# A change to a kernel

A Trainium2 kernel in Tile. Each change is traced through the code before it is run; then its result is given, and at the end why.

## The inputs

The reference program's inputs, by name, type and shape:

~~~text
L0_attn_hidden_states: float32 [2, 1024, 256]
L0_attn_Wqkv_w: float32 [4096, 256]
L0_attn_Wqkv_b: float32 [4096]
L0_attn_lambda_q1: float32 [128]
L0_attn_lambda_k1: float32 [128]
L0_attn_lambda_q2: float32 [128]
L0_attn_lambda_k2: float32 [128]
L0_attn_subln_w: float32 [256]
L0_attn_out_w: float32 [256, 2048]
L0_attn_out_b: float32 [256]
L0_ffn_W1: float32 [1024, 256]
L0_ffn_W2: float32 [256, 1024]
L0_ffn_W3: float32 [1024, 256]
L1_attn_Wq: float32 [256, 256]
L1_attn_bq: float32 [256]
L1_attn_Wk: float32 [256, 256]
L1_attn_bk: float32 [256]
L1_attn_Wv: float32 [256, 256]
L1_attn_bv: float32 [256]
L1_attn_Wo: float32 [256, 256]
L1_attn_bo: float32 [256]
L1_ffn_w12: float32 [8, 256, 256]
L1_ffn_w3: float32 [8, 256, 128]
L1_ffn_router_w: float32 [8, 256]
L1_ffn_expert_bias: float32 [8]
L1_ffn_sw1: float32 [1024, 256]
L1_ffn_sw2: float32 [1024, 256]
L1_ffn_sw3: float32 [256, 1024]
~~~

## The kernel

This version passes the check below. Parts that the changes do not touch are left out, as marked.

~~~python
import math
from collections import deque
from contextlib import ExitStack
from functools import partial
import concourse.bass as bass
import concourse.tile as tile
from concourse import mybir
from concourse.masks import make_identity
from concourse._compat import with_exitstack
F32 = mybir.dt.float32
F32R = mybir.dt.float32r
U32 = mybir.dt.uint32
BF16 = mybir.dt.bfloat16
AF = mybir.ActivationFunctionType
ALU = mybir.AluOpType
AX = mybir.AxisListType
PSUM = bass.MemoryType.PSUM
P = 128
B, S, D = 2, 1024, 256
NT = B * S
NCH = NT // P
NB = NT // 512
CB = S // P
EPS = 1e-5
NEG = -1.0e30
G = 4
HD = 128
LAMBDA_INIT = 0.8 - 0.6 * math.exp(-0.3 * 1)
QSCALE = HD ** -0.5
FF = 1024
NF = FF // P
NH, DH = 16, 16
NTL = 2
RD = 4 * DH
RS = 126
RM = RS + 2
HQ = 4
E = 8
NS = 2 * NT // P + E - 1
def spread(main, *others):
    n = len(main)
    done = [0] * len(others)
    for i, step in enumerate(main):
        step()
        for j, o in enumerate(others):
            want = (i + 1) * len(o) // n
            while done[j] < want:
                o[done[j]]()
                done[j] += 1
@with_exitstack
def block_kernel(ctx: ExitStack, tc: tile.TileContext, t: dict, out: bass.AP):
    nc = tc.nc
    const = ctx.enter_context(tc.tile_pool(name="const", bufs=1))
    xpool = ctx.enter_context(tc.tile_pool(name="xpool", bufs=1))
    xtp = ctx.enter_context(tc.tile_pool(name="xtp", bufs=4))
    small = ctx.enter_context(tc.tile_pool(name="small", bufs=4))
    wf = ctx.enter_context(tc.tile_pool(name="wf", bufs=1))
    psum = {}
    def banks(stack, name, wide, tags):
        pool = stack.enter_context(tc.tile_pool(name=name, bufs=1, space=PSUM))
        psum.update(pool=pool, wide=wide, bank=(8 - 2 * wide) // len(tags))
        psum.update(tags=tags, next=0)
    def ps_wide(name):
        return psum["pool"].tile([P, 2, 512], F32, tag="s", name=name, bufs=psum["wide"])
    def ps_bank(name, tag=None):
        if tag is None:
            tag = psum["tags"][psum["next"] % len(psum["tags"])]
            psum["next"] += 1
        return psum["pool"].tile([P, 512], F32, tag=tag, name=name, bufs=psum["bank"])
    xs = [xpool.tile([P, D], F32, tag=f"x{c}", name=f"x{c}") for c in range(NCH)]
    def load_x(chunks):
        for c in chunks:
            nc.sync.dma_start(out=xs[c], in_=t["x"][c * P : (c + 1) * P, :])
    load_x(range(4))
    ctx.enter_context(tc.manual_schedule(engines={mybir.EngineType.PE}))
    ident = const.tile([P, P], F32, tag="ident", name="ident")
    make_identity(nc, ident)
    mask_qk = const.tile([P, P], F32, tag="mask_qk", name="mask_qk")
    nc.gpsimd.memset(mask_qk, 0.0)
    nc.gpsimd.affine_select(
        out=mask_qk, in_=mask_qk, compare_op=ALU.is_ge, fill=NEG, base=0,
        pattern=[[-1, P]], channel_multiplier=1,
    )
    mask_kq = const.tile([P, P], F32, tag="mask_kq", name="mask_kq")
    nc.gpsimd.memset(mask_kq, 0.0)
    nc.gpsimd.affine_select(
        out=mask_kq, in_=mask_kq, compare_op=ALU.is_ge, fill=NEG, base=0,
        pattern=[[1, P]], channel_multiplier=-1,
    )
    neg_half = const.tile([P, 2], F32, tag="neg_half", name="neg_half")
    nc.gpsimd.memset(neg_half, -0.5)
    def load(pool, shape, src, name, tag=None, bufs=None):
        w = pool.tile(shape, F32, tag=tag or name, name=name, bufs=bufs)
        nc.sync.dma_start(out=w, in_=src)
        return w
    def rsqrt(dst, src, scale, n):
        nc.gpsimd.tensor_scalar(dst, src, scale, EPS, ALU.mult, ALU.add)
        nc.gpsimd.tensor_tensor(dst, dst, neg_half[:, :n], ALU.pow)
    def layernorm(xc, dst=None):
        st = small.tile([P, 6], F32, tag="ln_st", name="ln_st")
        nc.vector.bn_stats(st, xc)
        mv = small.tile([P, 2], F32, tag="ln_mv", name="ln_mv")
        nc.vector.bn_aggr(mv, st)
        rs = small.tile([P, 1], F32, tag="ln_rs", name="ln_rs")
        rsqrt(rs, mv[:, 1:2], 1.0, 1)
        nc.vector.tensor_scalar(
            xc if dst is None else dst, xc, mv[:, 0:1], rs, ALU.subtract, ALU.mult
        )
    def transposed(blk):
        xt = xtp.tile([P, 2, 512], F32, tag="xt", name=f"xt{blk}")
        pt = ps_wide("pxt")
        for kc in range(2):
            for c in range(4):
                nc.tensor.transpose(
                    pt[:, kc, c * P : (c + 1) * P],
                    xs[blk * 4 + c][:, kc * P : (kc + 1) * P],
# ... lines 117 to 121 left out
    def project(dst, w, cols, xt):
        for kc in range(2):
            nc.tensor.matmul(
                dst, lhsT=w[:, kc, cols], rhs=xt[:, kc, :], start=kc == 0, stop=kc == 1
            )
    l0 = ExitStack()
    banks(l0, "ps0", 2, ["po", "m"])
    wgp = l0.enter_context(tc.tile_pool(name="wgp", bufs=2))
    l0c = l0.enter_context(tc.tile_pool(name="l0c", bufs=1))
    qkv = l0.enter_context(tc.tile_pool(name="qkv", bufs=2))
    wk = l0.enter_context(tc.tile_pool(name="wk", bufs=2))
    def load_group(g, queue=nc.sync):
        wg = wgp.tile([P, 2, 1024], F32, tag="wg", name=f"wg{g}")
        queue.dma_start(out=wg, in_=t["wqkv"][g])
        return wg
# ... lines 137 to 148 left out
    bqs = l0c.tile([P, 16], F32, tag="bqs", name="bqs")
    nc.vector.tensor_scalar(bqs, bqk[:, :16], QSCALE, None, ALU.mult)
    lprod = l0c.tile([P, 2, HD], F32, tag="lprod", name="lprod")
    nc.vector.tensor_tensor(lprod, lam4[:, 0:2, :], lam4[:, 2:4, :], ALU.mult)
    lsum = l0c.tile([P, 2], F32, tag="lsum", name="lsum")
    nc.vector.tensor_reduce(lsum, lprod, AX.X, ALU.add)
    lexp = l0c.tile([P, 2], F32, tag="lexp", name="lexp")
    nc.scalar.activation(lexp, lsum, AF.Exp)
    neglam = l0c.tile([P, 1], F32, tag="neglam", name="neglam")
# ... lines 158 to 167 left out
    def hadamard_w2():
        raw = qkv.tile([P, NF, D], F32, tag="w", name="w2raw")
        nc.sync.dma_start(out=raw, in_=t["w2"].rearrange("(c p) n -> p c n", p=P))
        tmp = qkv.tile([P, NF, D], F32, tag="w", name="w2tmp")
        dst = wf.tile([P, NF, D], F32, tag="wc", name="w2h")
        def step(f2):
            pw = ps_bank("pw2", "m")
            for i in range(2):
                nc.tensor.matmul(
                    pw[:, i * D : (i + 1) * D], lhsT=had, rhs=raw[:, 2 * f2 + i, :],
                    start=True, stop=True,
                )
            nc.scalar.copy(
                tmp[:, 2 * f2 : 2 * f2 + 2, :].rearrange("p c n -> p (c n)"), pw
            )
            if f2 == NF // 2 - 1:
                butterflies()
        def butterflies():
            src, to = tmp, dst
            for h in (1, 2, 4):
                sv = src.rearrange("p (a two h) n -> p a two (h n)", two=2, h=h)
                tv = to.rearrange("p (a two h) n -> p a two (h n)", two=2, h=h)
                nc.gpsimd.tensor_tensor(tv[:, :, 0], sv[:, :, 0], sv[:, :, 1], ALU.add)
                nc.gpsimd.tensor_tensor(tv[:, :, 1], sv[:, :, 0], sv[:, :, 1], ALU.subtract)
                src, to = to, src
        return dst, [partial(step, f2) for f2 in range(NF // 2)]
    def l0_block(g, b):
        blk = dict(g=g, b=b, q=[[None, None], [None, None]], k=[None, None], v=[None, None])
        def q_step(n, hh, m):
            if m == 0:
                blk["q"][n][hh] = qkv.tile(
                    [P, 2, 512], F32, tag=f"q{n}", name=f"q{g}{b}{n}{hh}", bufs=(4, 2)[n]
                )
            i = 2 * hh + m
            pq = ps_bank("pq", "m")
            project(pq, wgs[g], bass.ts(i, P), xts[2 * b + n])
            nc.scalar.activation(
                blk["q"][n][hh][:, m, :], pq, AF.Identity,
                bias=bqs[:, 4 * g + i : 4 * g + i + 1], scale=QSCALE,
            )
        def k_step(n, m):
            if m == 0:
                blk["k"][n] = qkv.tile([P, 2, 512], F32, tag=f"k{n}", name=f"k{g}{b}{n}", bufs=2 - n)
            pk = ps_bank("pk", "m")
            project(pk, wgs[g], bass.ds(512 + m * P, P), xts[2 * b + n])
            j = 16 + 2 * g + m
            nc.vector.tensor_scalar(
                blk["k"][n][:, m, :], pk, bqk[:, j : j + 1], None, ALU.add
            )
        def v_step(n, half):
            if half == 0:
                blk["v"][n] = qkv.tile([P, 4, D], F32, tag=f"v{n}", name=f"v{g}{b}{n}", bufs=2 - n)
            pv = ps_bank("pv", "m").rearrange("p (i n) -> p i n", i=2)
            for i in range(2):
                for kc in range(2):
                    nc.tensor.matmul(
                        pv[:, i, :], lhsT=xts[2 * b + n][:, kc, bass.ts(2 * half + i, P)],
                        rhs=wgs[g][:, kc, 768:1024], start=kc == 0, stop=kc == 1,
# ... lines 226 to 230 left out
        def half(n):
            return [
                partial(q_step, n, 0, 0), partial(k_step, n, 0), partial(q_step, n, 0, 1),
                partial(k_step, n, 1), partial(v_step, n, 0), partial(q_step, n, 1, 0),
                partial(q_step, n, 1, 1), partial(v_step, n, 1),
            ]
        blk["steps"] = [half(0), half(1)]
        return blk
    def l0_step(blk, qi, hh, pair):
# ... lines 240 to 243 left out
        ssum = small.tile([P, 2], F32, tag="ssum", name="ssum")
        def scores(m):
            sc = ps_wide("sc")
            scf = sc.rearrange("p a n -> p (a n)")
            for k0 in range(0, w, 512):
                k1 = min(k0 + 512, w)
                nc.tensor.matmul(
                    scf[:, k0:k1], lhsT=blk["q"][n][hh][:, m, bass.ts(qi % 4, P)],
                    rhs=blk["k"][k0 // 512][:, m, : k1 - k0], start=True, stop=True,
                )
            nc.vector.tensor_tensor(
                scf[:, w - P : w], scf[:, w - P : w], mask_qk, ALU.add
            )
            nm = small.tile([P, 1], F32, tag="nm", name="nm")
            nc.vector.tensor_reduce(nm, scf[:, :w], AX.X, ALU.max, negate=True)
            e = wk.tile([P, S], F32, tag=f"e{m}", name=f"e{m}", bufs=3 - m)
            nc.scalar.activation(
# ... lines 261 to 263 left out
            if m == 1:
                es = hold["e"]
                rr = small.tile([P, 2], F32, tag="rr", name="rr")
                nc.vector.reciprocal(rr, ssum)
                cf = small.tile([P, 1], F32, tag="cf", name="cf")
# ... lines 269 to 275 left out
        def turn(half):
# ... lines 277 to 280 left out
            if half == 0:
                hold["pT"] = wk.tile([P, S], F32, tag="pT", name="pT")
# ... lines 283 to 285 left out
            for i in range(i1):
                nc.tensor.transpose(pt[:, bass.ts(i, P)], p[:, bass.ts(k0 + i, P)], ident)
            if half == 0:
                nc.scalar.copy(pT[:, : i1 * P], pt[:, : i1 * P])
            else:
                nc.vector.tensor_copy(pT[:, 512 : 512 + i1 * P], pt[:, : i1 * P])
        def values():
            if hh == 0:
                pair["po"] = ps_bank("po", "po")
            po = pair["po"]
            for kc in range(qi + 1):
                nc.tensor.matmul(
                    po[:, hh * D : (hh + 1) * D], lhsT=hold["pT"][:, bass.ts(kc, P)],
                    rhs=blk["v"][kc // 4][:, kc % 4, :], start=kc == 0, stop=kc == qi,
                )
            if hh == 1:
                norm()
        def norm():
            po, r1 = pair["po"], pair["r1"]
            ss = small.tile([P, 2], F32, tag="ss", name="ss")
            sq = wk.tile([P, D], F32, tag="sq", name="sq", bufs=1)
# ... lines 307 to 311 left out
            rs = small.tile([P, 2], F32, tag="rs", name="rs")
            rsqrt(rs, ss, 1.0 / D, 2)
            nc.gpsimd.tensor_tensor(rs, rs, r1, ALU.mult)
            on = pair["on"] = wk.tile([P, 4, P], F32, tag="on", name="on")
# ... lines 316 to 321 left out
    def l0_out(blk, qi, pair):
        g, c = blk["g"], blk["b"] * CB + qi
        def turn():
            pt = ps_bank("pot", "m")
            for i in range(4):
                nc.tensor.transpose(pt[:, bass.ts(i, P)], pair["on"][:, i, :], ident)
            oT = pair["oT"] = wk.tile([P, 4, P], F32, tag="oT", name="oT")
            nc.scalar.copy(oT.rearrange("p c n -> p (c n)"), pt)
        def product():
            py = ps_bank("py", "m")
            for i in range(4):
                nc.tensor.matmul(
                    py[:, :D], lhsT=pair["oT"][:, i, :], rhs=outw[:, 4 * g + i, :],
                    start=i == 0, stop=i == 3,
                )
            nc.vector.tensor_tensor(xs[c], xs[c], py[:, :D], ALU.add)
            if g == G - 1:
                layernorm(xs[c])
        return turn, product
    def gated(sgs, hT, wa, cols_a, wb, cols_b, xt):
        def step(f):
            pg = ps_wide("pg")
            project(pg[:, 0, :], wa, cols_a(f), xt)
            project(pg[:, 1, :], wb, cols_b(f), xt)
            sg = sgs()
            nc.scalar.activation(sg, pg[:, 0, :], AF.Sigmoid)
            nc.vector.tensor_tensor(sg, sg, pg[:, 0, :], ALU.mult)
            nc.vector.tensor_tensor(hT(f), sg, pg[:, 1, :], ALU.mult)
        return [partial(step, f) for f in range(NF)]
    def f0_down(blk, hT):
        def step(c):
            po = ps_bank("pd")
            for f in range(NF):
                nc.tensor.matmul(
                    po[:, :D], lhsT=hT(f)[:, bass.ts(c, P)], rhs=w2h[:, f, :],
                    start=f == 0, stop=f == NF - 1,
                )
            xc = xs[4 * blk + c]
            nc.vector.tensor_tensor(xc, xc, po[:, :D], ALU.add)
            layernorm(xc)
        return [partial(step, c) for c in range(4)]
    blocks = [l0_block(g, b) for g in range(G) for b in range(B)]
    def turn_x(blk):
        xts[blk] = transposed(blk)
        for c in range(4 * blk, 4 * blk + 4):
            nc.gpsimd.tensor_tensor(xs[c], xs[c], outb, ALU.add)
# ... lines 368 to 370 left out
    turn_x(1)
    fill = deque()
    for i, blk in enumerate(blocks):
        fill.extend(blk["steps"][1])
        if i + 1 < len(blocks):
            fill.extend(blocks[i + 1]["steps"][0])
    flow = deque()
    outs = deque()
# ... lines 379 to 395 left out
            scores(1)
        values()
        if product:
            product()
        if ended:
            outs.append(ended)
    for i, blk in enumerate(blocks):
        g, b = blk["g"], blk["b"]
        if b == 0 and g + 1 < G:
            wgs.append(load_group(g + 1))
        if i == 0:
            w2h, hadamard = hadamard_w2()
        for qi in range(CB):
            if i == 0 and qi == 3:
                turn_x(2)
            if i == 0 and qi == 6:
                turn_x(3)
            pair = {"r1": small.tile([P, 2], F32, tag="r1", name="r1", bufs=6)}
            for hh in range(2):
                scores, turn, values = l0_step(blk, qi, hh, pair)
                if i == 1 and hadamard:
                    hadamard.pop(0)()
                l0_round(scores, fill)
                flow.append((turn, values, l0_out(blk, qi, pair) if hh else None))
    xt = transposed(0)
    h0 = [qkv.tile([P, NF // 2, 512], F32, tag="w", name=f"h0{i}") for i in range(2)]
    f0 = deque(
        gated(
            lambda: wk.tile([P, S], F32, tag="e1", name="sg")[:, :512],
            lambda f: h0[f // 4][:, f % 4, :], w1, lambda f: bass.ts(f, P),
            w3, lambda f: bass.ts(f, P), xt,
        )
    )
    while flow:
        l0_round(None, f0)
    flow.extend([(lambda half: None, lambda: None, None)] * 4)
    while outs:
        l0_round(None, f0)
    while f0:
        f0.popleft()()
    for step in f0_down(0, lambda f: h0[f // 4][:, f % 4, :]):
        step()
    l0.close()
    wl = ctx.enter_context(tc.tile_pool(name="wl", bufs=1))
    wq = load(wl, [P, 2, D], t["wq"].rearrange("(k p) f -> p k f", p=P), "wq")
    wkk = load(wl, [P, 2, D], t["wk"].rearrange("(k p) f -> p k f", p=P), "wkk")
    wv = load(wl, [P, 2, D], t["wv"].rearrange("(k p) f -> p k f", p=P), "wv")
    wo = load(wl, [P, 2, D], t["wo"].rearrange("(k p) f -> p k f", p=P), "wo")
    bq1 = load(wl, [P, NTL], t["bq1"], "bq1")
    bk1 = load(wl, [P, NTL], t["bk1"], "bk1")
    slope = load(wl, [P, 1], t["slope"], "slope")
    sgn = load(wl, [P, 2], t["sgn"], "sgn")
    bv1 = load(wl, [P, D], t["bv1"].partition_broadcast(P), "bv1")
    bo1 = load(wl, [P, D], t["bo1"].partition_broadcast(P), "bo1")
    wr = load(wl, [P, 2, E], t["wr"].rearrange("(k p) e -> p k e", p=P), "wr")
    be = load(wl, [P, E], t["be"].partition_broadcast(P), "be")
    big = ctx.enter_context(tc.tile_pool(name="big", bufs=1))
    def hidden(i):
        return big.tile([P, NF, 512], F32, tag=f"big{i % 3}", name="hidden")
    banks(ctx, "ps1", 3, ["po", "m"])
    rt = ctx.enter_context(tc.tile_pool(name="rt", bufs=1))
    chosen = rt.tile([P, 2, NCH, E], F32, tag="chosen", name="chosen")
    used = rt.tile([P, NCH, E], F32, tag="used", name="used")
    share = rt.tile([P, 2, NCH], F32, tag="share", name="share")
    slot = rt.tile([P, 2, NCH], U32, tag="slot", name="slot")
    wrow = rt.tile([P, NS], U32, tag="wrow", name="wrow")
    ones = rt.tile([P, P], F32, tag="ones", name="ones")
    nc.gpsimd.memset(ones, 1.0)
    earlier = rt.tile([P, P], F32, tag="earlier", name="earlier")
    nc.gpsimd.affine_select(
        out=earlier, in_=ones, compare_op=ALU.is_ge, fill=0.0, base=-1,
        pattern=[[1, P]], channel_multiplier=-1,
    )
    steps = rt.tile([P, NS], F32, tag="steps", name="steps")
    nc.gpsimd.iota(
        steps, pattern=[[P, NS]], base=0, channel_multiplier=0,
        allow_small_or_imprecise_dtypes=True,
    )
    lane = rt.tile([P, 1], F32, tag="lane", name="lane")
    nc.gpsimd.iota(
        lane, pattern=[[0, 1]], base=0, channel_multiplier=1,
        allow_small_or_imprecise_dtypes=True,
    )
    mid = ExitStack()
    l1c = mid.enter_context(tc.tile_pool(name="l1c", bufs=1))
    w1p = mid.enter_context(tc.tile_pool(name="w1p", bufs=2))
    identb = l1c.tile([P, P], BF16, tag="identb", name="identb")
    nc.vector.tensor_copy(identb, ident)
    maskb = l1c.tile([P, 2, P], BF16, tag="maskb", name="maskb")
    nc.vector.tensor_copy(maskb[:, 0, :], mask_qk)
    nc.vector.tensor_copy(maskb[:, 1, :], mask_kq)
    va = l1c.tile([P, CB, NH, 32], F32, tag="va", name="va")
    nc.gpsimd.memset(va, 0.0)
    nc.gpsimd.memset(va[:, :, :, DH : DH + 1], 1.0)
    al = l1c.tile([P, S], F32, tag="al", name="al")
    nc.gpsimd.iota(
        al, pattern=[[1, S]], base=-(S - 1), channel_multiplier=0,
        allow_small_or_imprecise_dtypes=True,
    )
    nc.gpsimd.tensor_scalar(al, al, slope, None, ALU.mult)
    alh = w1p.tile([P, S], F32R, tag="pe", name="alh", bufs=5)
    nc.scalar.activation(alh, al, AF.Identity, scale=sgn[:, 0:1])
    nc.gpsimd.tensor_scalar(al, al, sgn[:, 1:2], None, ALU.mult)
    nc.gpsimd.tensor_tensor(al.bitcast(F32R), al, alh.bitcast(F32), ALU.add)
    xg = tc.dram_tile([NS * P, D], F32, name="xg")
    yg = tc.dram_tile([NS * P, D], F32, name="yg")
    zero = l1c.tile([P, D], F32, tag="zero", name="zero")
    nc.gpsimd.memset(zero, 0.0)
    cleared = [
        nc.sync.dma_start(out=xg[j * P : (j + 1) * P, :], in_=zero) for j in range(NS)
    ]
    def temp(name):
        return w1p.tile([P, 2, 512], F32, tag="pe", name=name, bufs=5)
    def half_temp():
        return temp("sg")[:, 0, :]
    def f0_gated(blk, to):
        xt = transposed(blk)
        hT = hidden(blk - 1)
        to.append(lambda f: hT[:, f, :])
        return gated(
            half_temp, to[-1],
            w1, lambda f: bass.ts(f, P), w3, lambda f: bass.ts(f, P), xt,
        )
    def l1_begin(b, xt2):
        def turn(n):
            xt2.append(transposed(2 * b + n))
            for c in range(4 * n, 4 * n + 4):
                nc.gpsimd.tensor_tensor(xs[b * CB + c], xs[b * CB + c], bo1, ALU.add)
        return [partial(turn, n) for n in range(2)]
    NQ = NH // HQ
    def l1_values(xt2):
        def step(n):
            pv = ps_wide("pv1").rearrange("p a (b n) -> p (a b) n", b=2)
            for c in range(4):
                for kc in range(2):
                    nc.tensor.matmul(
                        pv[:, c, :], lhsT=xt2[n][:, kc, bass.ts(c, P)],
                        rhs=wv[:, kc, :], start=kc == 0, stop=kc == 1,
                    )
            for c in range(4):
                nc.vector.tensor_tensor(
                    va[:, 4 * n + c, :, :DH],
                    pv[:, c, :].rearrange("p (h e) -> p h e", e=DH),
                    bv1.rearrange("p (h e) -> p h e", e=DH),
                    ALU.add,
                )
        return [partial(step, n) for n in range(2)]
    def l1_project(tl, xt2, qk):
        def side(i, n):
            w, bias = ((wq, bq1), (wkk, bk1))[i]
            if n == 0:
                qk.append(w1p.tile([P, 2, S], F32R, tag=f"hl{i}", name=f"hl{i}", bufs=1))
            hi, lo = (qk[i][:, e, n * 512 : (n + 1) * 512] for e in range(2))
            pq = ps_bank("pq1", "m")
            project(pq, w, bass.ts(tl, P), xt2[n])
            nc.scalar.activation(hi, pq, AF.Identity, bias=bias[:, tl : tl + 1])
            nc.vector.scalar_tensor_tensor(
                lo, pq, bias[:, tl : tl + 1], hi.bitcast(F32), ALU.add, ALU.subtract
            )
        return [partial(side, i, n) for i in range(2) for n in range(2)]
    parts = [None] * 4
    def l1_parts(i):
        pool = big if i else l1c
        parts[i] = pool.tile([P, 2, 2, S], F32R, tag=f"big{i - 1}", name=f"qk{i}")
        for e in range(2):
            for r, v in ((RD, 1.0 - e), (RD + 32, 1.0 * e)):
                nc.gpsimd.memset(parts[i][r : r + 32, e, :, :].bitcast(F32), v)
    def l1_stack(u, qk):
        def pair(p):
            q, k = (a.bitcast(F32) for a in qk)
            to_ = parts[2 * (u % 2) + p].bitcast(F32)
            rows = []
            for j in range(2):
                n = HQ * (u % NQ) + 2 * p + j
                rows.append(slice(DH * (n % 8), DH * (n % 8) + DH))
                nc.sync.dma_start(out=to_[:32, 1, j, :], in_=k[rows[j]])
                nc.sync.dma_start(out=to_[RD : RD + 2, 1, j, :], in_=al[2 * n : 2 * n + 2])
            nc.gpsimd.tensor_copy(
                to_[32:64, 1, :, :].bitcast(F32R), to_[:32, 1, :, :].bitcast(F32R)
            )
            for j in range(2):
                for i in range(2):
                    nc.sync.dma_start(
                        out=to_[32 * i : 32 * i + 32, 0, j, :],
                        in_=q[rows[j], i : i + 1].to_broadcast([DH, 2, S]),
                    )
        return [partial(pair, p) for p in range(2)]
    def l1_maxima(u):
        mx = small.tile([P, CB, HQ], F32, tag="mx", name="mx", bufs=2)
        mp = small.tile([P, 2, 2, 2, 2, 4], F32, tag="mp", name="mp", bufs=2)
        def chunk(qi, k0, p, halves):
            w = (qi + 1) * P
            k1 = min(k0 + 512, w)
            sc = ps_wide("sm")
            st = parts[2 * (u % 2) + p]
            for j in range(2):
                nc.tensor.matmul(
                    sc[:, j, : k1 - k0], lhsT=st[:RS, 0, j, bass.ts(qi, P)],
                    rhs=st[:RS, 1, j, k0:k1], start=True, stop=k1 < w,
                )
                if k1 == w:
                    nc.tensor.matmul(
                        sc[:, j, k1 - k0 - P : k1 - k0], lhsT=identb, rhs=maskb[:, 0, :],
                        start=False, stop=True,
                    )
            to = mx[:, qi, 2 * p : 2 * p + 2]
            if w > 512:
                to = small.tile([P, 2], F32, tag=f"mx{k0}", name="mxp")
                halves.append(to)
            nc.vector.tensor_reduce(
                to.unsqueeze(2), sc[:, :, : k1 - k0], AX.X, ALU.max, negate=True
            )
            if len(halves) == 2:
                nc.vector.tensor_tensor(
                    mx[:, qi, 2 * p : 2 * p + 2], halves[0], halves[1], ALU.min
                )
        def split(p, half):
            m = mx[:, 4 * half : 4 * half + 4, 2 * p : 2 * p + 2].rearrange("p i h -> p h i")
            hi, lo = mp[:, p, half, :, 0, :], mp[:, p, half, :, 1, :]
            nc.vector.tensor_copy(hi.bitcast(F32R), m)
            nc.vector.tensor_tensor(lo, m, hi, ALU.subtract)
        def splits(p, halves):
            for half in halves:
                split(p, half)
        def turn(p, halves):
            n = 16 * len(halves)
            pm = ps_bank("pm", "m")
            nc.tensor.transpose(
                pm[:n, :P],
                mp[:, p, halves[-1] : halves[0] + 1].rearrange("p a h e i -> p (a h e i)"),
                ident,
            )
            mT = w1p.tile([32, P], F32, tag="mT", name="mT")
            nc.scalar.copy(mT[:n], pm[:n, :P])
            for half in halves:
                for j in range(2):
                    r = 16 * (half - halves[-1]) + 8 * j
                    nc.sync.dma_start(
                        out=parts[2 * (u % 2) + p][
                            RS:RM, 0, j, half * 512 : (half + 1) * 512
                        ].bitcast(F32),
                        in_=mT[r : r + 8, :],
                    )
        out = []
        for p, halves in (0, (1, 0)), (1, (1,)), (1, (0,)):
            steps = []
            for half in halves:
                for qi in range(4 * half, 4 * half + 4):
                    two = []
                    for k0 in reversed(range(0, (qi + 1) * P, 512)):
                        steps.append(partial(chunk, qi, k0, p, two))
            out.append((steps, partial(splits, p, halves), partial(turn, p, halves)))
        return out
    def l1_attend(u):
        hold = {}
        def scores(qb, kc, p, pes):
            q0 = max(kc * P, qb * 512)
            w = (qb + 1) * 512 - q0
            sc = ps_wide("sk")
            st = parts[2 * (u % 2) + p]
            for j in range(2):
                nc.tensor.matmul(
                    sc[:, j, :w], lhsT=st[:RM, 1, j, bass.ts(kc, P)],
                    rhs=st[:RM, 0, j, q0 : q0 + w], start=True, stop=kc < 4 * qb,
                )
                if kc >= 4 * qb:
                    nc.tensor.matmul(
                        sc[:, j, :P], lhsT=identb, rhs=maskb[:, 1, :], start=False, stop=True
                    )
            pe = temp("pe")
            nc.scalar.activation(pe[:, :, :w], sc[:, :, :w], AF.Exp, scale=DH ** -0.5)
            pes.append((w, pe))
        def values(qb, kc, pes):
            if kc == 0:
                hold["po"] = ps_bank("po1", "po")
            for h in range(HQ):
                w, pe = pes[h // 2]
                nc.tensor.matmul(
                    hold["po"][32 * h : 32 * h + 32, 512 - w :],
                    lhsT=va[:, kc, HQ * (u % NQ) + h, :], rhs=pe[:, h % 2, :w],
                    start=kc == 0, stop=kc == 4 * qb + 3,
                )
            if kc == 4 * qb + 3:
                if qb == 1:
                    hold["oT"] = w1p.tile([P, 2, 512], F32, tag="oT1", name="oT1", bufs=1)
                nc.scalar.copy(hold["oT"][:, qb, :], hold["po"])
                extra.append(partial(out, qb))
        def out(qb):
            pt = ps_bank("pt1", "m")
            for i in range(4):
                nc.tensor.transpose(
                    pt[:, bass.ts(i, P)], hold["oT"][:, qb, bass.ts(i, P)], ident
                )
            pv = pt.rearrange("p (a e) -> p a e", e=32)
            rd = small.tile([P, 16, 1], F32, tag="rd", name="rd")
            nc.vector.reciprocal(rd, pv[:, :, DH : DH + 1])
            c0 = HQ * (u % NQ) * DH
            for i in range(4):
                nc.vector.tensor_tensor(
                    osb[:, 4 * qb + i, c0 : c0 + 64].rearrange("p (j e) -> p j e", e=DH),
                    pv[:, 4 * i : 4 * i + 4, :DH],
                    rd[:, 4 * i : 4 * i + 4, :].to_broadcast([P, 4, DH]),
                    ALU.mult,
                )
        groups = []
        for qb in (1, 0):
            for kc in range(4 * qb + 4):
                pes = []
                groups.append(
                    (partial(scores, qb, kc, 0, pes), partial(scores, qb, kc, 1, pes),
                     partial(values, qb, kc, pes))
                )
        return groups
    def l1_out(b):
        hold = {}
        def turn(n):
            pt = ps_wide("pto").rearrange("p a n -> p (a n)")
            for i in range(4):
                for kc in range(2):
                    nc.tensor.transpose(
                        pt[:, (2 * i + kc) * P : (2 * i + kc + 1) * P],
                        osb[:, 4 * n + i, bass.ts(kc, P)], ident,
                    )
            to = temp("aT").rearrange("p a n -> p (a n)")
            hold["aT"] = to.rearrange("p (i c n) -> p i c n", i=4, c=2)
            nc.scalar.copy(to[:, :512], pt[:, :512])
            nc.vector.tensor_copy(to[:, 512:], pt[:, 512:])
        def product(n):
            py = ps_wide("py1").rearrange("p a (b n) -> p (a b) n", b=2)
            for i in range(4):
                for kc in range(2):
                    nc.tensor.matmul(
                        py[:, i, :], lhsT=hold["aT"][:, i, kc, :], rhs=wo[:, kc, :],
                        start=kc == 0, stop=kc == 1,
                    )
            for i in range(4):
                xc = xs[b * CB + 4 * n + i]
                nc.vector.tensor_tensor(xc, xc, py[:, i, :], ALU.add)
                layernorm(xc)
        return [partial(f, n) for n in (1, 0) for f in (turn, product)]
    NU = B * NQ
    xt2 = [[], []]
    qk = [[] for _ in range(NU // 2)]
    hs = [None]
    for blk in range(1, NB):
        main = f0_gated(blk, hs)
        beside = []
        if blk > 1:
            beside.append(f0_down(blk - 1, hs[blk - 1]))
        if blk > 1:
            l1_parts(blk - 2)
        if blk == 3:
            beside.append(
                l1_begin(0, xt2[0]) + l1_project(0, xt2[0], qk[0])
                + l1_stack(0, qk[0])
            )
        spread(main, *beside)
    sw1 = load(wf, [P, 2, FF], t["sw1"].rearrange("(k p) f -> p k f", p=P), "sw1", tag="wa")
    sw2 = load(wf, [P, 2, FF], t["sw2"].rearrange("(k p) f -> p k f", p=P), "sw2", tag="wb")
    l1_parts(2)
    (sma, splita, turna), (smb, splitb, turnb), (smc, splitc, turnc) = l1_maxima(0)
    spread(
        f0_down(NB - 1, hs[NB - 1]), l1_values(xt2[0]),
        sma + [splita] + smb[:2] + [turna] + smb[2:] + [splitb] + smc[:2] + [turnb]
        + smc[2:] + [splitc],
    )
    l1_parts(3)
    osb = wf.tile([P, CB, D], F32, tag="wc", name="osb")
    extra = deque([turnc])
    late = None
    rank = const.tile([P, 4, E], F32, tag="rank", name="rank")
    nc.gpsimd.iota(
        rank, pattern=[[0, 4], [-1, E]], base=E, channel_multiplier=0,
        allow_small_or_imprecise_dtypes=True,
    )
    def route(blk, xt):
        def tl(name, n=E):
            return small.tile([P, 4, n], F32, tag="rt_" + name, name="rt_" + name, bufs=2)
        def wide(a):
            return a.to_broadcast([P, 4, E])
        pr = ps_bank("pr", "m")
        prv = pr[:, : 4 * E].rearrange("p (c e) -> p c e", e=E)
        for c in range(4):
            for kc in range(2):
                nc.tensor.matmul(
                    prv[:, c, :], lhsT=xt[:, kc, bass.ts(c, P)], rhs=wr[:, kc, :],
                    start=kc == 0, stop=kc == 1,
                )
        sc = tl("sc")
        nc.scalar.activation(sc, prv, AF.Sigmoid)
        sel = tl("sel")
        nc.vector.tensor_tensor(
            sel, sc, be.unsqueeze(1).to_broadcast([P, 4, E]), ALU.add
        )
        picked = []
        for i in range(2):
            mx = tl(f"mx{i}", 1)
            nc.vector.tensor_reduce(mx, sel, AX.X, ALU.max)
            cand = tl(f"cand{i}")
            nc.vector.tensor_tensor(cand, sel, wide(mx), ALU.is_equal)
            nc.vector.tensor_tensor(cand, cand, rank, ALU.mult)
            first = tl(f"first{i}", 1)
            nc.vector.tensor_reduce(first, cand, AX.X, ALU.max)
            oh = tl(f"oh{i}")
            nc.vector.tensor_tensor(oh, cand, wide(first), ALU.is_equal)
            nc.vector.tensor_copy(chosen[:, i, 4 * blk : 4 * blk + 4, :], oh)
            picked.append(oh)
            if i == 0:
                nc.vector.scalar_tensor_tensor(
                    sel, oh, -3.0e38, sel, ALU.mult, ALU.add
                )
        comb = tl("comb")
        nc.vector.tensor_tensor(comb, picked[0], picked[1], ALU.add)
        nc.vector.tensor_copy(used[:, 4 * blk : 4 * blk + 4, :], comb)
        nc.vector.tensor_tensor(comb, comb, sc, ALU.mult)
        tot = tl("tot", 1)
        nc.vector.tensor_reduce(tot, comb, AX.X, ALU.add)
        nc.vector.tensor_scalar(tot, tot, 1e-9, None, ALU.add)
        nc.vector.reciprocal(tot, tot)
        nc.vector.tensor_tensor(comb, comb, wide(tot), ALU.mult)
        for i in range(2):
            part = tl(f"part{i}")
            nc.vector.tensor_tensor(part, picked[i], comb, ALU.mult)
            nc.vector.tensor_reduce(
                share[:, i, 4 * blk : 4 * blk + 4].unsqueeze(2), part, AX.X, ALU.add
            )
    def prefix(wp, name, src, n, inner):
        cur = wp.tile([P, n, inner], F32, tag=name + "0", name=name, bufs=1)
        nc.vector.memset(cur[:, 0, :], 0.0)
        nc.vector.tensor_copy(cur[:, 1:, :], src[:, : n - 1, :])
        k = 1
        while k < n:
            nxt = wp.tile([P, n, inner], F32, tag=f"{name}{k}", name=name, bufs=1)
            nc.vector.tensor_copy(nxt[:, :k, :], cur[:, :k, :])
            nc.vector.tensor_tensor(nxt[:, k:, :], cur[:, k:, :], cur[:, : n - k, :], ALU.add)
            cur, k = nxt, 2 * k
        return cur
    def places_of_tokens(wp):
        before = prefix(wp, "cum", used, NCH, E)
        mine = wp.tile([P, E, 1], F32, tag="mine", name="mine", bufs=1)
        nc.vector.tensor_reduce(mine, used.rearrange("p c e -> p e c"), AX.X, ALU.add)
        pp = ps_bank("pp", "m")
        flat = lambda a: a.rearrange("p c e -> p (c e)")
        nc.tensor.matmul(pp[:, :P], lhsT=earlier, rhs=flat(used), start=True, stop=False)
        nc.tensor.matmul(pp[:, :P], lhsT=ones, rhs=flat(before), start=False, stop=True)
        nc.tensor.matmul(pp[:, P : P + E], lhsT=ones, rhs=flat(mine), start=True, stop=True)
        more = wp.tile([P, E, NCH], F32, tag="more", name="more", bufs=1)
        nc.vector.tensor_tensor(
            more, pp[:, P : P + E].unsqueeze(2).to_broadcast([P, E, NCH]),
            steps[:, :NCH].unsqueeze(1).to_broadcast([P, E, NCH]), ALU.is_gt,
        )
        tiles = wp.tile([P, E, 1], F32, tag="tiles", name="tiles", bufs=1)
        nc.vector.tensor_reduce(tiles, more, AX.X, ALU.add)
        first = prefix(wp, "first", tiles, E, 1)
        end = wp.tile([P, E, 1], F32, tag="end", name="end", bufs=1)
        nc.vector.tensor_tensor(end, first, tiles, ALU.add)
        nc.vector.tensor_scalar(end, end, float(P), None, ALU.mult)
        nc.vector.tensor_scalar(first, first, float(P), None, ALU.mult)
        place = wp.tile([P, NCH, E], F32, tag="place", name="place", bufs=1)
        nc.vector.tensor_tensor(
            place, pp[:, :P].rearrange("p (c e) -> p c e", e=E),
            flat(first).unsqueeze(1).to_broadcast([P, NCH, E]), ALU.add,
        )
        for i in range(2):
            at = wp.tile([P, NCH, E], F32, tag=f"at{i}", name=f"at{i}", bufs=1)
            nc.vector.tensor_tensor(at, chosen[:, i], place, ALU.mult)
            sum_ = wp.tile([P, NCH, 1], F32, tag=f"sum{i}", name=f"sum{i}", bufs=1)
            nc.vector.tensor_reduce(sum_, at, AX.X, ALU.add)
            nc.vector.tensor_copy(slot[:, i, :], sum_.rearrange("p c o -> p (c o)"))
        past = wp.tile([P, NS, E], F32, tag="past", name="past", bufs=1)
        nc.vector.tensor_tensor(
            past, flat(end).unsqueeze(1).to_broadcast([P, NS, E]),
            steps.unsqueeze(2).to_broadcast([P, NS, E]), ALU.is_le,
        )
        who = wp.tile([P, NS, 1], F32, tag="who", name="who", bufs=1)
# ... lines 871 to 875 left out
    def f1_turn(blk):
        f1[blk]["xt"] = transposed(blk)
    def f1_route(blk):
        route(blk, f1[blk]["xt"])
    def f1_shared(sgs, blk):
        hS = hidden(blk)
        f1[blk]["s"] = hS
        return gated(
            sgs, lambda f: hS[:, f, :], sw1, lambda f: bass.ts(f, P), sw2,
            lambda f: bass.ts(f, P), f1[blk]["xt"],
        )
# ... lines 887 to 960 left out
    wp = ctx.enter_context(tc.tile_pool(name="f1p", bufs=3))
    acc = [wp.tile([P, D], F32, tag=f"acc{c}", name=f"acc{c}", bufs=1) for c in range(NCH)]
    def f1_down(c):
        hS = f1[c // 4]["s"]
        po = ps_bank("pd1")
        for f in range(NF):
            nc.tensor.matmul(
                po[:, :D], lhsT=hS[:, f, bass.ts(c % 4, P)], rhs=sw3[:, f, :],
                start=f == 0, stop=f == NF - 1,
            )
        nc.vector.tensor_tensor(acc[c], xs[c], po[:, :D], ALU.add)
    def wait_for(inst, others):
        for o in others:
            tc.add_manual_dep(
                inst.ins, o.ins.name,
                mybir.DependencyInfo(mybir.DependencyClass.Sync, mybir.DependencyReason.DATA),
                reason="rows of the tiles",
            )
    sent = []
    def send():
        for c in range(NCH):
            for i in range(2):
                d = nc.gpsimd.indirect_dma_start(
                    out=xg[:, :],
                    out_offset=bass.IndirectOffsetOnAxis(ap=slot[:, i, c : c + 1], axis=0),
                    in_=xs[c], in_offset=None,
                )
                for o in sent:
                    tc.declare_no_dep(d.ins, o.ins, reason="other rows")
                wait_for(d, cleared)
                sent.append(d)
    def f1_expert(j):
        hold = {}
        def fetch():
            hold["w"] = wp.tile([P, 3 * D], F32, tag="we", name="we", bufs=6)
            nc.gpsimd.indirect_dma_start(
                out=hold["w"], out_offset=None, in_=t["we"],
                in_offset=bass.IndirectOffsetOnAxis(ap=wrow[:, j : j + 1], axis=0),
            )
            hold["x"] = wp.tile([P, D], F32, tag="xj", name="xj", bufs=6)
            d = nc.sync.dma_start(out=hold["x"], in_=xg[j * P : (j + 1) * P, :])
            wait_for(d, sent)
        def turn():
            pt = ps_wide("pxj")[:, 0, :]
            for kc in range(2):
                nc.tensor.transpose(pt[:, bass.ts(kc, P)], hold["x"][:, bass.ts(kc, P)], ident)
            hold["xT"] = wp.tile([P, D], F32, tag="xjT", name="xjT")
            nc.scalar.copy(hold["xT"], pt[:, :D])
        def hidden():
            ph = ps_wide("ph")
            for kc in range(2):
                nc.tensor.matmul(
                    ph[:, 0, :D], lhsT=hold["xT"][:, bass.ts(kc, P)],
                    rhs=hold["w"][:, kc * D : (kc + 1) * D], start=kc == 0, stop=kc == 1,
                )
            h = wp.tile([P, P], F32, tag="hj", name="hj")
            nc.scalar.activation(h, ph[:, 0, :P], AF.Sigmoid)
            nc.vector.tensor_tensor(h, h, ph[:, 0, :P], ALU.mult)
            nc.vector.tensor_tensor(h, h, ph[:, 0, P:D], ALU.mult)
            hold["h"] = h
        def turn_hidden():
            pt = ps_bank("phj", "m")
            nc.tensor.transpose(pt[:, :P], hold["h"], ident)
            hold["hT"] = wp.tile([P, P], F32, tag="hjT", name="hjT")
            nc.vector.tensor_copy(hold["hT"], pt[:, :P])
        def product():
            py = ps_bank("pyj", "po")
            nc.tensor.matmul(
                py[:, :D], lhsT=hold["hT"], rhs=hold["w"][:, 2 * D :], start=True, stop=True
            )
            y = wp.tile([P, D], F32, tag="yj", name="yj")
            nc.scalar.copy(y, py[:, :D])
            nc.sync.dma_start(out=yg[j * P : (j + 1) * P, :], in_=y)
        return fetch, turn, hidden, turn_hidden, product
    ys = [[] for _ in range(NCH)]
    def f1_gather(c):
        for i in range(2):
            g = wp.tile([P, D], F32, tag="yt", name="yt", bufs=12)
            nc.gpsimd.indirect_dma_start(
                out=g, out_offset=None, in_=yg[:, :],
                in_offset=bass.IndirectOffsetOnAxis(ap=slot[:, i, c : c + 1], axis=0),
            )
            ys[c].append(g)
    eps = const.tile([P, 1], F32, tag="eps", name="eps")
    nc.gpsimd.memset(eps, EPS)
    def f1_join(c):
        hold = {}
        def first():
            for i in range(2):
                nc.vector.scalar_tensor_tensor(
                    acc[c], ys[c][i], share[:, i, c : c + 1], acc[c], ALU.mult, ALU.add
                )
            st = small.tile([P, 6], F32, tag="ln_st", name="ln_st")
            nc.vector.bn_stats(st, acc[c])
            mv = hold["mv"] = small.tile([P, 2], F32, tag="ln_mv", name="ln_mv")
            nc.vector.bn_aggr(mv, st)
            rs = hold["rs"] = small.tile([P, 1], F32, tag="ln_rs", name="ln_rs")
            nc.scalar.activation(rs, mv[:, 1:2], AF.Sqrt, bias=eps)
        def second():
            mv, rs = hold["mv"], hold["rs"]
            nc.vector.reciprocal(rs, rs)
            y = wp.tile([P, D], F32, tag="y", name="y")
            nc.vector.tensor_scalar(y, acc[c], mv[:, 0:1], rs, ALU.subtract, ALU.mult)
            nc.sync.dma_start(out=out[c * P : (c + 1) * P, :], in_=y)
# ... lines 1065 to 1073 left out
    sgs = lambda: wp.tile([P, 512], F32, tag="sg", name="sg")
# ... lines 1075 to 1079 left out
    def tile_step(j):
        if j + 4 < NS:
            experts[j + 4][0]()
        for k in range(4):
            if 0 <= j - k < NS:
                experts[j - k][k + 1]()
    spread([partial(tile_step, j) for j in range(NS + 3)], shared[4:])
    order = [4, 5, 6, 7, 0, 8, 9, 10, 1, 11, 12, 13, 2, 14, 15, 3]
    AHEAD = 5
# ... lines 1089 to 1104 left out
def _arrays(i):
# ... lines 1106 to 1138 left out
    d = {
# ... lines 1140 to 1143 left out
        "lam": np.stack(
            [a["L0_attn_lambda_" + n] for n in ("q1", "q2", "k1", "k2")]
        ),
        "outw": a["L0_attn_out_w"].T,
# ... lines 1148 to 1171 left out
def kernel(**inputs):
    import concourse.bacc as _bacc
    import concourse.tile as _tile
    from concourse.bass_utils import run_bass_kernel_spmd as _run
    nc = _bacc.Bacc("TRN2", target_bir_lowering=False, num_devices=1)
    arrays, args = {}, {}
    for name, a in _arrays(inputs).items():
        arrays[f"in_{name}_dram"] = a
        args[name] = nc.dram_tensor(
            f"in_{name}_dram", a.shape, mybir.dt.from_np(a.dtype), kind="ExternalInput"
        ).ap()
    out = nc.dram_tensor("out_dram", (NT, D), F32, kind="ExternalOutput").ap()
# ... lines 1184 to 1188 left out
~~~

## The check

Each version is built for the chip and then run in the instruction-level simulator with its race detector on. The run must end, and the outputs must be finite and agree with the reference within bounds. A version can fail by a data race, a semaphore race, a deadlock, NaN or inf, wrong values, a read of memory that it has not written, or a refusal by the build. The simulator fills memory that was never written with NaN and refuses most reads of bytes that still belong to an earlier tile. Tile gives a tile its slot at its first write; tiles of one tag take their slots in the order in which the code first writes them, while other ready work may be reordered; a deadlock over slots is found when the kernel is built.

## Change 1, to the kernel above

~~~diff
--- before.py
+++ after.py
@@ -593,7 +593,8 @@
                     sc[:, j, : k1 - k0], lhsT=st[:RS, 0, j, bass.ts(qi, P)],
                     rhs=st[:RS, 1, j, k0:k1], start=True, stop=k1 < w,
                 )
-                if k1 == w:
+            if k1 == w:
+                for j in range(2):
                     nc.tensor.matmul(
                         sc[:, j, k1 - k0 - P : k1 - k0], lhsT=identb, rhs=maskb[:, 0, :],
                         start=False, stop=True,
@@ -658,7 +659,8 @@
                     sc[:, j, :w], lhsT=st[:RM, 1, j, bass.ts(kc, P)],
                     rhs=st[:RM, 0, j, q0 : q0 + w], start=True, stop=kc < 4 * qb,
                 )
-                if kc >= 4 * qb:
+            if kc >= 4 * qb:
+                for j in range(2):
                     nc.tensor.matmul(
                         sc[:, j, :P], lhsT=identb, rhs=maskb[:, 1, :], start=False, stop=True
                     )
~~~

### Trace

1. The diff, in order.
 - Hunk 1, `chunk` in `l1_maxima`: the mask matmul (`lhsT=identb, rhs=maskb[:, 0, :]`, `start=False, stop=True`) leaves the score loop over `j` and gets its own loop over `j` under `if k1 == w:`. It touches the PSUM tile `sc` (tag `s`, `[P, 2, 512]` F32), `identb` and `maskb`.
 - Hunk 2, `scores` in `l1_attend`: the same move under `if kc >= 4 * qb:`, with `maskb[:, 1, :]` and `sc[:, j, :P]`.
 - No tile, tag, pool, shape or operand is added. The TensorE order changes from S0 M0 S1 M1 to S0 S1 M0 M1.

2. Python scoping. In `chunk`, `w`, `k1` and `sc` are set before the first loop; `k1 == w` does not depend on `j`. In `scores`, `kc` and `qb` are arguments, and `q0`, `w`, `sc` precede the loop. After the moved blocks, `chunk` reads `qi`, `p`, `k0`, `halves`, while `scores` reads `pe` and `w`; neither reads `j`. The new loop binds its own `j`, so no stale index arises.

3. Does S1's `start=True` now wipe bits that M0 needs? Previously M0 ran before S1; now S1 stands between S0 and M0, so two accumulation groups are open together. `ps_wide` gives `[P, 2, 512], F32`: each `j` plane is 512 * 4 = 2048 bytes, and the tile is 4096 bytes. The Trainium skill's PSUM page states that a first matmul clears the bits only in the 2 KiB bank holding its output, over the quadrants it writes. PSUM tiles are padded to banks, and the pool `ps1` holds 3 * 2 banks for `s` plus one each for `po` and `m`, eight in all, so plane 0 and plane 1 are whole separate banks. S1 clears only plane 1. Plane 0 keeps its set bits, and M0 adds.

4. Columns by hand in `chunk`.
 - `qi=0`: w=128, k0=0, k1=128. S0 and S1 write columns 0 to 127; M0 and M1 address `0:128`.
 - `qi=4`, k0=512 first: w=640, k1=640, scores write 0 to 127, masks `640-512-128 = 0` to 128. Then k0=0: k1=512 is not 640, no mask, and `stop=k1 < w` is true.
 - `qi=7`: w=1024, k0=512, k1=1024, scores 0 to 511, masks 384 to 512.
 Every mask column was written by its own plane's score matmul, on all 128 output partitions, so the add meets set bits and true data.

5. Columns in the attend `scores`.
 - `qb=1, kc=0`: q0=512, w=512, `kc >= 4` false, `stop` true, no mask.
 - `qb=1, kc=4`: q0=512, w=512, masks on 0 to 127 of each plane.
 - `qb=1, kc=7`: q0=896, w=128, mask covers the whole written range.
 - `qb=0, kc=0`: q0=0, w=512, masks on 0 to 127.
 The set is the same as before. `stop` is false exactly where a mask follows, and each plane receives exactly one closing `stop=True`.

6. Can the reader of `sc` run before M1 or M0? `tensor_reduce(... sc[:, :, : k1 - k0] ...)` and `activation(pe[:, :, :w], sc[:, :, :w], AF.Exp ...)` still stand after both loops in code. Tile records each access and makes the reader wait for the writes to both planes. The PE queue is under `manual_schedule`, and the skill's TensorE page has matmuls start and complete in program order, so M1 is now last for both planes; no reader sits between S1 and M0.

7. Could weight loading go astray with the new neighbours? M0 and M1 share `identb` as stationary operand, and S1 follows S0 with different `st[...]` slices. Each matmul names its own `lhsT`, and the weight pull-ahead described for TensorE does not reorder the MATMULs. Operand dtypes per instruction are unchanged: F32R with F32R, BF16 with BF16, fp32 output in PSUM.

8. Slot order and deadlock. `sc` gets its slot at S0, which remains its first write. `temp("pe")` and `mx` stay later. The first-write order in tags `s` and `pe` is untouched, and no new wait is introduced between PE and another engine: M0 depends on `identb` and `maskb`, written in setup before any `chunk` call, and on S0 on the same queue. No cycle can form from that.

9. The bodies marked as left out (`l0_round`, `transposed` and others) do not lie between the moved matmuls, so they decide nothing here.

10. Weighing. The riskiest new access is M0 adding into plane 0 after S1's `start=True`. It is closed by `tile([P, 2, 512], F32, tag="s", ...)`, which places the planes in separate banks. Sums, order for readers and slots stay the same, so a pass is forecast.

Verdict before the run: it passes the check (chance of passing: 96 in 100).

### Result

The version passed the check. It also gave the right result on a Trainium2 chip.

## Why change 1 passed

A near version produced NaN or inf:

~~~text
NonfiniteError: dt.float32@sk_8311_set:[[1024, 128], [1, 1024]]_acted has 2 nonfinite elements, 0.00152587890625%
~~~

From that version to this one:

~~~diff
--- before.py
+++ after.py
@@ -594,5 +594,6 @@
                     rhs=st[:RS, 1, j, k0:k1], start=True, stop=k1 < w,
                 )
-                if k1 == w:
+            if k1 == w:
+                for j in range(2):
                     nc.tensor.matmul(
                         sc[:, j, k1 - k0 - P : k1 - k0], lhsT=identb, rhs=maskb[:, 0, :],
@@ -657,13 +658,13 @@
                 nc.tensor.matmul(
                     sc[:, j, :w], lhsT=st[:RM, 1, j, bass.ts(kc, P)],
-                    rhs=st[:RM, 0, j, q0 : q0 + w], start=True, stop=True,
-                )
+                    rhs=st[:RM, 0, j, q0 : q0 + w], start=True, stop=kc < 4 * qb,
+                )
+            if kc >= 4 * qb:
+                for j in range(2):
+                    nc.tensor.matmul(
+                        sc[:, j, :P], lhsT=identb, rhs=maskb[:, 1, :], start=False, stop=True
+                    )
             pe = temp("pe")
             nc.scalar.activation(pe[:, :, :w], sc[:, :, :w], AF.Exp, scale=DH ** -0.5)
-            if kc >= 4 * qb:
-                nc.gpsimd.affine_select(
-                    out=pe[:, :, :P], in_=pe[:, :, :P], pattern=[[0, 2], [1, P]],
-                    compare_op=ALU.is_ge, fill=0.0, base=0, channel_multiplier=-1,
-                )
             pes.append((w, pe))
         def values(qb, kc, pes):
~~~

The move could most easily have broken plane 0: S1's `start=True` now runs between S0 and the mask matmul M0, which must still add to S0's result. The skill's PSUM page says a first matmul clears written bits only in its own 2 KiB bank. `ps_wide` gives `[P, 2, 512], F32`, so each plane is 512 * 4 = 2048 bytes and, with bank-padded PSUM tiles, has a bank to itself. S1 leaves plane 0's bits set, and M0 adds. Both masks still precede the `AF.Exp` read.

The near version shows what the mask prevents. Its score group closed at `stop=True`, `AF.Exp` ran on unmasked scores, and `affine_select` zeroed future keys only afterwards. The maxima cover causal columns only, so the subtracted maximum does not bound a future key's score, and `al`, an iota that grows with the key index times `slope`, raises later keys if the slopes, whose values are not printed, are positive. The exponential can then overflow. The message reports a nonfinite `_acted` value over `[[1024, 128], [1, 1024]]`: 2 of 131072 elements, exactly 0.00152587890625%. That size fits `pe` with `w` = 512, likely a diagonal step such as `qb=0, kc=0` or `qb=1, kc=4`; the message does not name the step. This version adds NEG through `maskb[:, 1, :]` before the exponential.

The trace in hindsight. Step 3 decided the case: the two planes occupy separate banks, with 3 * 2 + 1 + 1 = 8 banks in `ps1`. Steps 4 to 6 close the columns and the reader order. The pass settles for the simulator, and the separate chip result for trn2, the doubt over two groups open at once. Step 9 set the left-out bodies aside without leaning on them. The trace did not discuss why the mask must precede `AF.Exp`; step 6 only keeps that order.

To carry over. When mask matmuls are moved behind another group's `start=True`, check that the two groups lie in different 2 KiB banks or quadrants, and that every mask still lands before the exponential reads the scores.
